# A change to a kernel

A Trainium2 kernel in Tile. Each change is traced through the code before it is run; then its result is given, and at the end why.

## The inputs

From the reference program:

~~~python
kernel_name = 'mk_seq_preln_d1_jaxref_r8_1b1e2f'
_drawn_inputs = setup_inputs
def setup_inputs(seed: int=0):
    np.random.seed(seed)
    _w = jnp.asarray
    def _L0_attn_setup():
        import jax, jax.numpy as jnp
        import numpy as np
        B, T, D = (2, 256, 128)
        H = 16
        HD = D // H
        key = jax.random.key(seed)
        ks = jax.random.split(key, 6)
        s = D ** (-0.5)
        x = jax.random.normal(ks[0], (B, T, D), dtype=jnp.float32)
        Wq = jax.random.normal(ks[1], (D, D), dtype=jnp.float32) * s
        Wk = jax.random.normal(ks[2], (D, D), dtype=jnp.float32) * s
        Wv = jax.random.normal(ks[3], (D, D), dtype=jnp.float32) * s
        Wo = jax.random.normal(ks[4], (D, D), dtype=jnp.float32) * s
        bo = jnp.zeros((D,), dtype=jnp.float32)
        return {'x': x, 'Wq': Wq, 'Wk': Wk, 'Wv': Wv, 'Wo': Wo, 'bo': bo}
    _L0_attn_in = _L0_attn_setup()
    def _L0_ffn_setup():
        import jax, jax.numpy as jnp
        import numpy as np
        TEMPERATURE = 1.0
        TOPK = 2
        key = jax.random.key(seed)
        ks = jax.random.split(key, 6)
        S, B, H, F, E = (256, 4, 128, 512, 8)
        x = jax.random.normal(ks[0], (S, B, H), dtype=jnp.float32)
        gate_w = jax.random.normal(ks[1], (E, H), dtype=jnp.float32) * (1.0 / np.sqrt(H))
        w1 = jax.random.normal(ks[2], (E, H, F), dtype=jnp.float32) * (1.0 / np.sqrt(H))
        b1 = jnp.zeros((E, F), dtype=jnp.float32)
        w2 = jax.random.normal(ks[3], (E, F, H), dtype=jnp.float32) * (1.0 / np.sqrt(F))
        b2 = jnp.zeros((E, H), dtype=jnp.float32)
        return {'x': x, 'gate_w': gate_w, 'w1': w1, 'b1': b1, 'w2': w2, 'b2': b2}
    _L0_ffn_in = _L0_ffn_setup()
    _d = {'L0_attn_x': _L0_attn_in['x'], 'L0_attn_Wq': _L0_attn_in['Wq'], 'L0_attn_Wk': _L0_attn_in['Wk'], 'L0_attn_Wv': _L0_attn_in['Wv'], 'L0_attn_Wo': _L0_attn_in['Wo'], 'L0_attn_bo': _L0_attn_in['bo'], 'L0_ffn_gate_w': _L0_ffn_in['gate_w'], 'L0_ffn_w1': _L0_ffn_in['w1'], 'L0_ffn_b1': _L0_ffn_in['b1'], 'L0_ffn_w2': _L0_ffn_in['w2'], 'L0_ffn_b2': _L0_ffn_in['b2']}
    _x0 = _d['L0_attn_x']
    _d['L0_attn_x'] = jax.random.normal(jax.random.fold_in(jax.random.key(seed), 1), (8, 512, 128), dtype=_x0.dtype)
    del _x0
    return _d
def setup_inputs(seed=0):
    import zlib
    import numpy as np
    out = dict(_drawn_inputs(seed))
    spreads = {'L0_attn_bo': (0.0, 0.1), 'L0_ffn_b1': (0.0, 0.274), 'L0_ffn_b2': (0.0, 0.1)}
    factors = {}
    for name, (base, spread) in spreads.items():
        noise = np.random.default_rng([zlib.crc32(name.encode()), seed]).standard_normal(out[name].shape)
        drawn = base * np.exp(spread * noise) if base else spread * noise
        out[name] = jnp.asarray(drawn.astype(out[name].dtype))
    for name, factor in factors.items():
        out[name] = (out[name] * factor).astype(out[name].dtype)
    return out
~~~

## The kernel

This version passes the check below. Parts that the changes do not touch are left out, as marked.

~~~python
from contextlib import ExitStack
import concourse.bass as bass
import concourse.tile as tile
from concourse import mybir
from concourse.bass import ts
from concourse.masks import make_identity, make_causal_mask
from concourse._compat import with_exitstack
F32 = mybir.dt.float32
I32 = mybir.dt.int32
BF16 = mybir.dt.bfloat16
AF = mybir.ActivationFunctionType
ALU = mybir.AluOpType
AX = mybir.AxisListType
PSUM = bass.MemoryType.PSUM
DRAM = bass.MemoryType.DRAM
P = 128
# ... lines 17 to 19 left out
def preln_attn_moe(ctx: ExitStack, tc: tile.TileContext, x, wq, wk, wv, wo, bo,
                   gate_w, w1, b1, w2, b2, out):
    nc = tc.nc
    V = nc.vector
    B, T, D = x.shape
    E, _, F = w1.shape
    H, HD = 16, 8
    NT = T // P
    G, HG = 4, 4
    NP = H // 2
    FC = F // P
    SCALE = HD ** -0.5
# ... lines 32 to 38 stand in the diff
        (((0, 1, 0), (1, 1, 2 * P)),),
    )
    T_UNITS = (
        (((0, 0, 0),), ((1, 0, 0),)),
# ... lines 43 to 55 stand in the diff
    dram = ctx.enter_context(tc.tile_pool(name="dram", bufs=2, space=DRAM))
    slots = ctx.enter_context(tc.tile_pool(name="slots", bufs=1, space=DRAM))
    ps_sc = ctx.enter_context(tc.tile_pool(name="ps_sc", bufs=4, space=PSUM))
    ps_mm = ctx.enter_context(tc.tile_pool(name="ps_mm", bufs=3, space=PSUM))
    ps_o = ctx.enter_context(tc.tile_pool(name="ps_o", bufs=1, space=PSUM))
    def load_x(b):
        t = const.tile([P, NT, D], F32, tag=f"x{b}", name=f"x_{b}")
        nc.sync.dma_start(out=t, in_=x[b].rearrange("(c p) d -> p c d", p=P))
        return t
    xt = {0: load_x(0)}
    def load_w(w, name):
        t = const.tile([P, D], F32, tag=name, name=name)
# ... lines 68 to 73 left out
    xt[1] = load_x(1)
    ident = const.tile([P, P], F32, tag="ident", name="ident")
# ... lines 76 to 85 left out
    ones = const.tile([P, E], F32, tag="ones", name="ones")
# ... lines 87 to 90 left out
    ones_bf = const.tile([P, P], BF16, tag="onesbf", name="ones_bf")
    nc.gpsimd.memset(ones_bf, 1.0)
    empty = const.tile([P, XROW], F32, tag="empty", name="empty")
# ... lines 94 to 96 left out
    def packed_buffers(k):
        q2 = const.tile([P, H, T], BF16, tag=f"q2{k}", name=f"q2{k}")
        k2 = const.tile([P, H, T], BF16, tag=f"k2{k}", name=f"k2{k}")
        nc.sync.dma_start(out=k2[KS : KS + 2], in_=ones_bf)
        q2_buf.append(q2)
        k2_buf.append(k2)
        va = const.tile([P, NT, H, VC], F32, tag=f"va{k}", name=f"va{k}")
        nc.gpsimd.memset(va[:, :, :, HD:], 1.0)
        va_buf.append(va)
        pm = const.tile([P, HG, 4, 4], F32, tag=f"pm{k}", name=f"pm{k}")
        nc.gpsimd.memset(pm, NEG)
        pm_buf.append(pm)
    packed_buffers(0)
# ... lines 110 to 128 stand in the diff
        yield -0.5
        nc.gpsimd.memset(lower_bf, 1.0)
        nc.gpsimd.affine_select(
            out=lower_bf, in_=lower_bf, pattern=[[1, P]], compare_op=ALU.is_gt,
            fill=0.0, base=0, channel_multiplier=-1,
        )
        nc.gpsimd.iota(
# ... lines 136 to 142 stand in the diff
            )
        for e in range(E):
            nc.gpsimd.memset(rev[:, :, e : e + 1], float(E - e))
        gw_raw = const.tile([E, D], F32, tag="gwraw", name="gw_raw")
# ... lines 147 to 154 stand in the diff
            nc.tensor.transpose(pt[:, :n], src, ident[:n, :n])
            nc.vector.tensor_copy(
                dst if n == E else dst.rearrange("p e c -> p (e c)"), pt[:, :n]
# ... lines 158 to 174 stand in the diff
            pieces.append((
# ... lines 176 to 184 stand in the diff
                    empty.unsqueeze(1).to_broadcast([P, m, XROW]),
                ))
# ... lines 187 to 203 stand in the diff
        )
        for c in range(NT):
            nc.vector.tensor_scalar(
# ... lines 207 to 213 stand in the diff
        xnT = work.tile([P, T], F32, tag=f"xnT{name[0]}", name=f"xnT_{name}", bufs=1)
        nc.scalar.copy(xnT, pt)
        return xn, xnT
    packed, shifted, attended, added = set(), set(), set(), set()
    def project():
        by_fours = []
        for n, w in (("wq4", wq_sb), ("wk4", wk_sb)):
            w4 = const.tile([P, D], F32, tag=n, name=n)
            nc.scalar.copy(
                w4.rearrange("k (g d h) -> k g d h", g=G, h=HG),
                w.rearrange("k (g h d) -> k g d h", g=G, h=HG),
            )
            by_fours.append(w4)
        for b in range(B):
# ... lines 228 to 235 stand in the diff
                k_parts = slots.tile([G, 3, HD, HG, T], BF16, tag="kparts", name="kparts_0")
            else:
                q_parts = dram.tile([5, HD, H, T], BF16, tag="qparts", name=f"qparts_{b}")
                k_parts = dram.tile([3, HD, H, T], BF16, tag="kparts", name=f"kparts_{b}")
            part, rest, pq = {}, {}, {}
            def dense(s, w):
                pq[s] = mm_tile(f"pq_{b}_{s}")
                if b == 0:
                    w = by_fours[s]
                nc.tensor.matmul(pq[s], lhsT=w, rhs=xnT, start=True, stop=True)
                part[s] = work.tile([P, 3, T], BF16, tag="part", name=f"part_{b}_{s}")
                nc.scalar.copy(part[s][:, 0, :], pq[s])
            def first_rest(s):
                rest[s] = work.tile([P, T], F32, tag="rest", name=f"rest_{b}_{s}")
# ... lines 250 to 334 left out
        late = []
        def transposed(b, g, nh):
            pt = mm_tile(f"nmTp_{b}_{g}").bitcast(BF16)
            nc.tensor.transpose(
                pt[:32, :P], nh.rearrange("p l n u t -> p (l n u t)"), ident_bf
            )
            nmT = small.tile([32, P], BF16, tag="nmT", name=f"nmT_{b}_{g}")
            nc.scalar.copy(nmT, pt[:32, :P])
            late.append(lambda: rows(b, g, nmT))
        def rows(b, g, nmT):
            for l in range(2):
                (nc.scalar if b == 0 else nc.sync).dma_start(
                    out=q2_buf[b % 2][KS + l : KS + l + 1, HG * g : HG * g + HG],
                    in_=nmT[16 * l : 16 * l + 16],
                )
            shifted.add((b, g, 2))
# ... lines 351 to 408 left out
    def in_order(ins):
        for last in (selects[0], indirect[0]):
            if last is not None:
                tc.add_manual_dep(
# ... lines 413 to 419 left out
    def attend():
        products, late, on = [], [], {}
# ... lines 422 to 457 left out
                on[b] = work.tile([P, NT, D], F32, tag="on", name=f"on_{b}", bufs=1)
# ... lines 459 to 491 left out
        for b in range(B):
            for g in range(G):
# ... lines 494 to 496 left out
                for i, unit in enumerate(T_UNITS):
                    pts = []
                    for pr in range(2):
# ... lines 500 to 516 left out
                        for at in ((0,), (0, 3), (0,))[i]:
# ... lines 518 to 521 left out
                            selects[0] = nc.gpsimd.affine_select(
                                out=d, in_=d, pattern=[[0, 2], [1, P]],
                                compare_op=ALU.is_ge, fill=0.0, base=0,
                                channel_multiplier=-1,
                            )
                        pts.append(pt)
                        go_on()
                    products.append(lambda b=b, g=g, pts=pts, unit=unit, i=i: product(
                        b, g, pts, unit, i == 0, i == 2))
                attended.add((b, g))
        t = B
        while products or late:
            t += 0.5 / 24
            yield t
# ... lines 536 to 555 stand in the diff
                    pl[:, c * E : (c + 1) * E], lhsT=x2T[:, ts(c, P)], rhs=gwT,
                    start=True, stop=True,
                )
            def t8(tag, dtype=F32):
                return small.tile([P, NT, E], dtype, tag=tag, name=f"{tag}_{b}", bufs=1)
            def t1(tag):
                return small.tile([P, NT], F32, tag=tag, name=f"{tag}_{b}", bufs=1)
# ... lines 563 to 579 stand in the diff
            for k in range(2):
                m = gate[:, b, k, :]
# ... lines 582 to 590 stand in the diff
                    left = t8("left")
                    V.scalar_tensor_tensor(left, f, -2.0, pb, ALU.mult, ALU.add)
                yield soon()
            sel = t8("sel", BF16)
            V.tensor_tensor(
# ... lines 596 to 601 stand in the diff
            else:
                V.tensor_copy(before[:, 0, :], carry[b - 1])
            for c in range(NT):
# ... lines 605 to 612 stand in the diff
                start=True, stop=False,
            )
            nc.tensor.matmul(
                pr[:, : NT * E], lhsT=ones_bf,
# ... lines 617 to 792 stand in the diff
                tc.declare_no_dep(
# ... lines 794 to 891 stand in the diff
        def store(left):
            while len(done) > left:
                b, c, n = done.pop(0)
                nc.sync.dma_start(
                    out=out[b].rearrange("(c p) d -> p c d", p=P)[:, c : c + n],
                    in_=xt[b][:, c : c + n],
# ... lines 898 to 905 stand in the diff
                    "p (j c d) -> p j c d", j=2, c=NT
                )
# ... lines 908 to 914 stand in the diff
                    for other in tiled[k]:
                        tc.add_manual_dep(
                            ins.ins, other.name,
                            mybir.DependencyInfo(
                                mybir.DependencyClass.Sync, mybir.DependencyReason.DATA
                            ),
# ... lines 921 to 927 stand in the diff
                            xt[b][:, c, :], y[:, j, c, :], gate[:, b, j, c : c + 1],
# ... lines 929 to 939 stand in the diff
    }
    lanes = []
    with tc.manual_schedule(engines=ORDERED):
        for gen in (setup(), project(), shifts(), attend(), route(), experts(), sums()):
            lanes.append([next(gen), len(lanes), gen])
        while lanes:
            lane = min(lanes)
            try:
                lane[0] = max(lane[0], next(lane[2]))
            except StopIteration:
                lanes.remove(lane)
# ... lines 951 to 953 left out
def kernel(**inputs):
# ... lines 955 to 961 left out
    for name in _INS:
        a = _np.ascontiguousarray(inputs[name])
        arrays[f"in_{name}_dram"] = a
        args.append(nc.dram_tensor(f"in_{name}_dram", a.shape, _mybir.dt.from_np(a.dtype), kind="ExternalInput").ap())
    for i, (shape, dtype) in enumerate(_OUTS):
        dt = _mybir.dt.from_np(_np.dtype(dtype))
        args.append(nc.dram_tensor(f"out_{i}_dram", shape, dt, kind="ExternalOutput").ap())
# ... lines 969 to 972 left out
~~~

## The check

Each version is built for the chip and then run in the instruction-level simulator with its race detector on. The run must end, and the outputs must be finite and agree with the reference within bounds. A version can fail by a data race, a semaphore race, a deadlock, NaN or inf, wrong values, a read of memory that it has not written, or a refusal by the build. The simulator fills memory that was never written with NaN and refuses most reads of bytes that still belong to an earlier tile. Tile gives a tile its slot at its first write; tiles of one tag take their slots in the order in which the code first writes them, while other ready work may be reordered; a deadlock over slots is found when the kernel is built.

## Change 1, to the kernel above

~~~diff
--- before.py
+++ after.py
@@ -32,7 +32,7 @@
     KS = 72
     LEAD = 0.55
     WARM = 40
-    XB = 4
+    XB = 3
     S_UNITS = (
         (((0, 3, 0),), ((1, 3, 0),)),
         (((0, 0, 0), (0, 2, P)), ((1, 0, 0), (1, 2, P))),
@@ -43,13 +43,24 @@
         (((0, 1, 0), (0, 3, 3 * P)), ((1, 1, 0), (1, 3, 3 * P))),
         (((0, 2, 0), (1, 2, 2 * P)),),
     )
-    GROUPS = ((0, 1, 2, 3), (4, 5, 6), (7,))
+    GROUPS = ((0, 1, 2, 3, 4, 5, 6), (7,))
     def tiles_of(n):
         return (2 * n * T + E * (P - 1)) // P
-    MAXT = max(tiles_of(len(g)) for g in GROUPS)
-    WROW = F + FC
+    def sure_tiles(n):
+        return -(-(2 * n * T - E * (P - 1)) // P)
+    STEPS = []
+    for k, b in ((0, 1), (0, 3), (0, 5), (0, 6), (1, 7)):
+        n = GROUPS[k].index(b) + 1
+        last = n == len(GROUPS[k])
+        given = sum(m for j, _, m, _ in STEPS if j == k)
+        STEPS.append((k, b, tiles_of(n) - given if last else sure_tiles(n) // 4 * 4 - given, last))
+    MAXT = max(m for _, _, m, _ in STEPS)
+    WROW = F + FC + D
     XROW = D + 2
     NTOK = max(len(g) for g in GROUPS) * T
+    NEW = 2 * P if len(GROUPS[0]) == 1 else T + P
+    ROOM = (len(GROUPS[0]) * T + P, T)
+    SPARE = E - 1
     const = ctx.enter_context(tc.tile_pool(name="const", bufs=1))
     work = ctx.enter_context(tc.tile_pool(name="work", bufs=2))
     small = ctx.enter_context(tc.tile_pool(name="small", bufs=2))
@@ -110,19 +121,19 @@
     def mm_tile(name):
         return ps_mm.tile([P, T], F32, tag="mm", name=name)
     lower_bf = const.tile([P, P], BF16, tag="lowerbf", name="lower_bf")
-    number = const.tile([1, MAXT, E], F32, tag="number", name="number")
-    slot_no = const.tile([P, MAXT], F32, tag="slotno", name="slot_no")
+    number = const.tile([P, MAXT, E], F32, tag="number", name="number")
+    place_no = const.tile([P, MAXT], F32, tag="placeno", name="place_no")
+    room = [const.tile([P, E + 1], F32, tag=f"room{k}", name=f"room{k}") for k in range(2)]
     token = const.tile([P, NT], F32, tag="token", name="token")
     gwT = const.tile([P, E], F32, tag="gwT", name="gwT")
     b1T = const.tile([P, E, FC], F32, tag="b1T", name="b1T")
     wrows = slots.tile([E, P, WROW], F32, tag="wrows", name="wrows")
     w2_sb = const.tile([P, FC * E * D], F32, tag="w2", name="w2_sb")
-    b2_sb = const.tile([3, E * D], BF16, tag="b2", name="b2_sb")
     xs, ys = [], []
-    for k, g in enumerate(GROUPS):
-        n = tiles_of(len(g))
-        xs.append(slots.tile([n * P, XROW], F32, tag=f"xs{k}", name=f"xs{k}"))
-        ys.append(slots.tile([2 * NTOK + n * P, D], F32, tag=f"ys{k}", name=f"ys{k}"))
+    for k in range(2):
+        n = E * ROOM[k] + SPARE * P
+        xs.append(slots.tile([n, XROW], F32, tag=f"xs{k}", name=f"xs{k}"))
+        ys.append(slots.tile([2 * NTOK + MAXT * P, D], F32, tag=f"ys{k}", name=f"ys{k}"))
     def setup():
         yield -0.95
         packed_buffers(1)
@@ -136,7 +147,12 @@
             number, pattern=[[1, MAXT], [0, E]], base=0, channel_multiplier=0,
             allow_small_or_imprecise_dtypes=True,
         )
-        for t in (slot_no, token):
+        for k in range(2):
+            nc.gpsimd.iota(
+                room[k], pattern=[[ROOM[k], E + 1]], base=0, channel_multiplier=0,
+                allow_small_or_imprecise_dtypes=True,
+            )
+        for t in (place_no, token):
             nc.gpsimd.iota(
                 t, pattern=[[P, t.shape[1]]], base=0, channel_multiplier=1,
                 allow_small_or_imprecise_dtypes=True,
@@ -147,8 +163,6 @@
         nc.sync.dma_start(out=gw_raw, in_=gate_w)
         b1_raw = const.tile([E * FC, P], F32, tag="b1raw", name="b1_raw")
         nc.sync.dma_start(out=b1_raw, in_=b1.rearrange("e (c f) -> (e c) f", f=P))
-        b2_raw = const.tile([E, D], F32, tag="b2raw", name="b2_raw")
-        nc.sync.dma_start(out=b2_raw, in_=b2)
         yield 0.4
         for dst, src, n in ((gwT, gw_raw, E), (b1T, b1_raw, E * FC)):
             pt = mm_tile(f"setup_{dst.name}")
@@ -158,17 +172,11 @@
             )
         yield 0.5
         nc.sync.dma_start(
-            out=wrows[:, :, F:].rearrange("e p c -> p e c"), in_=b1T
+            out=wrows[:, :, F : F + FC].rearrange("e p c -> p e c"), in_=b1T
         )
-        left = b2_raw
-        for l in range(3):
-            part = const.tile([E, D], BF16, tag=f"b2p{l}", name=f"b2p{l}")
-            V.tensor_copy(part, left)
-            nc.sync.dma_start(out=b2_sb[l : l + 1], in_=part)
-            if l < 2:
-                rest = const.tile([E, D], F32, tag=f"b2r{l}", name=f"b2r{l}")
-                V.tensor_tensor(rest, left, part, ALU.subtract)
-                left = rest
+        nc.sync.dma_start(
+            out=wrows[:, :, F + FC :], in_=b2.unsqueeze(1).to_broadcast([E, P, D])
+        )
         pieces = []
         for e in range(E):
             pieces.append((wrows[e, :, 0:F], w1[e]))
@@ -176,9 +184,9 @@
                 w2_sb.rearrange("p (c e h) -> p c e h", c=FC, e=E)[:, :, e],
                 w2[e].rearrange("(c p) h -> p c h", p=P),
             ))
-        for k in range(len(GROUPS)):
+        for k, c0 in ((0, E * ROOM[0] // P), (1, 0)):
             n = xs[k].shape[0] // P
-            for c in range(0, n, 4):
+            for c in range(c0, n, 4):
                 m = min(4, n - c)
                 pieces.append((
                     xs[k].rearrange("(c p) d -> p c d", p=P)[:, c : c + m],
@@ -187,17 +195,18 @@
         for n, (dst, src) in enumerate(pieces):
             yield 0.6 + 0.085 * n
             nc.sync.dma_start(out=dst, in_=src)
-    def layernorm_T(src, name, t):
+    def layernorm_T(src, name, t, each):
         stats = small.tile([P, NT, 6], F32, tag="stats", name=f"stats_{name}")
         mv = small.tile([P, NT, 2], F32, tag="mv", name=f"mv_{name}")
         for c in range(NT):
             nc.vector.bn_stats(stats[:, c, :], src[:, c, :])
             nc.vector.bn_aggr(mv[:, c, :], stats[:, c, :])
+            yield t[0] + each * (c + 1)
         rstd = small.tile([P, NT], F32, tag="rstd", name=f"rstd_{name}")
         ve = small.tile([P, NT], F32, tag="ve", name=f"ve_{name}")
         nc.vector.tensor_scalar(ve, mv[:, :, 1], EPS, None, ALU.add)
         nc.gpsimd.tensor_tensor(rstd, ve, mhalf, ALU.pow)
-        yield t[0]
+        yield t[1]
         xn = work.tile(
             [P, NT, D if name[0] == "a" else XROW], F32, tag=f"xn{name[0]}", name=f"xn_{name}",
             bufs=1 if name[0] == "a" else XB,
@@ -207,7 +216,9 @@
                 xn[:, c, :D], src[:, c, :], mv[:, c, 0:1], rstd[:, c : c + 1],
                 ALU.subtract, ALU.mult,
             )
-        yield t[1]
+            if c < NT - 1:
+                yield t[1] + each * (c + 1)
+        yield t[2]
         pt = mm_tile(f"xnTp_{name}")
         for c in range(NT):
             nc.tensor.transpose(pt[:, ts(c, P)], xn[:, c, :D], ident)
@@ -228,8 +239,10 @@
             yield b - 1.8
             if 0 < b < B - 1:
                 xt[b + 1] = load_x(b + 1)
-            yield b - 1.60
-            _, xnT = yield from layernorm_T(xt[b], f"a{b}", (b - 1.49, b - 1.42))
+            yield b - 1.70
+            _, xnT = yield from layernorm_T(
+                xt[b], f"a{b}", (b - 1.70, b - 1.50, b - 1.41), 0.025
+            )
             yield b - 1.36
             if b == 0:
                 q_parts = slots.tile([G, 5, HD, HG, T], BF16, tag="qparts", name="qparts_0")
@@ -536,20 +549,23 @@
             go_on()
     gate = const.tile([P, B, 2, NT], F32, tag="gate", name="gate")
     pick = const.tile([P, B, 2, NT * E], F32, tag="pick", name="pick")
-    rank = const.tile([P, B, NT * E], F32, tag="rank", name="rank")
-    xn2, carry, slot, owner, begin, scatters = {}, {}, {}, {}, {}, {}
+    xn2, carry, slot, owner, begin = {}, {}, {}, {}, {}
+    row_no, slot_no, given = {}, {}, {}
+    scatters, gathers = {}, {0: [], 1: []}
     def route():
         for b in range(B):
             group = next(g for g in GROUPS if b in g)
-            now = [b + 1.24]
-            def soon(step=0.03 if b == B - 1 else 0.035):
-                now[0] += step
+            now = [b + (1.24 if b < B - 1 else 1.14)]
+            step = 0.012 if b >= B - 2 else 0.018
+            def soon(steps=1.0, step=step):
+                now[0] += steps * step
                 return now[0]
             yield now[0]
+            t = [soon(0), soon(7), soon(4)]
             xn2[b], x2T = yield from layernorm_T(
-                xt[b], f"f{b}", (soon(0.06 if b == B - 1 else 0.09), soon())
-            )
-            yield soon()
+                xt[b], f"f{b}", t, step / 2 if b == B - 1 else step
+            )
+            yield soon(1.5)
             pl = mm_tile(f"pl_{b}")
             for c in range(NT):
                 nc.tensor.matmul(
@@ -563,17 +579,19 @@
             def wide(a):
                 return a.unsqueeze(2).to_broadcast([P, NT, E])
             lg = pl[:, : NT * E].rearrange("p (c e) -> p c e", e=E)
+            yield soon(1.5)
             mx = t1("mx")
             V.tensor_reduce(mx, lg, AX.X, ALU.max)
             ls = t8("ls")
             V.tensor_tensor(ls, lg, wide(mx), ALU.subtract)
             ex = t8("ex")
             nc.scalar.activation(ex, ls, AF.Exp)
-            yield soon()
+            yield soon(1.5)
             sm = t1("sm")
             V.tensor_reduce(sm, ex, AX.X, ALU.add)
             rs = t1("rs")
             V.reciprocal(rs, sm)
+            yield soon()
             pb = t8("pb")
             V.tensor_tensor(pb, ex, wide(rs), ALU.mult)
             left = pb
@@ -582,9 +600,11 @@
                 V.tensor_reduce(m, left, AX.X, ALU.max)
                 eq = t8(f"eq{k}")
                 V.tensor_tensor(eq, left, wide(m), ALU.is_equal)
+                yield soon()
                 V.tensor_tensor(eq, eq, rev, ALU.mult)
                 km = t1(f"km{k}")
                 V.tensor_reduce(km, eq, AX.X, ALU.max)
+                yield soon()
                 f = pick[:, b, k, :].rearrange("p (c e) -> p c e", e=E)
                 V.tensor_tensor(f, eq, wide(km), ALU.is_equal)
                 if k == 0:
@@ -596,6 +616,7 @@
                 sel.rearrange("p c e -> p (c e)"), pick[:, b, 0, :], pick[:, b, 1, :],
                 ALU.add,
             )
+            yield soon()
             before = small.tile([P, NT + 1, E], BF16, tag="before", name=f"before_{b}")
             if b == group[0]:
                 V.memset(before[:, 0, :], 0.0)
@@ -605,8 +626,10 @@
                 V.tensor_tensor(
                     before[:, c + 1, :], before[:, c, :], sel[:, c, :], ALU.add
                 )
+                if c == 1:
+                    yield soon()
             carry[b] = before[:, NT, :]
-            yield soon()
+            yield soon(1.5)
             pr = mm_tile(f"pr_{b}")
             nc.tensor.matmul(
                 pr[:, : NT * E], lhsT=lower_bf, rhs=sel.rearrange("p c e -> p (c e)"),
@@ -617,176 +640,229 @@
                 rhs=before[:, 0:NT, :].rearrange("p c e -> p (c e)"), start=False,
                 stop=True,
             )
-            V.tensor_copy(rank[:, b, :], pr[:, : NT * E])
-            if b == group[-1]:
-                yield soon()
-                yield from dispatch(GROUPS.index(group), soon)
-    def dispatch(k, soon):
-        group = GROUPS[k]
-        b0, n = group[0], len(group)
-        nt = tiles_of(n)
-        pc = mm_tile(f"pc_{k}")
-        nc.tensor.matmul(
-            pc[:, :E], lhsT=ones_bf, rhs=carry[group[-1]], start=True, stop=True
+            yield soon(1.5)
+            k = GROUPS.index(group)
+            at = t8("at")
+            V.tensor_tensor(
+                at, pr[:, : NT * E].rearrange("p (c e) -> p c e", e=E),
+                room[k][:, :E].unsqueeze(1).to_broadcast([P, NT, E]), ALU.add,
+            )
+            mine = small.tile([P, 2, NT * E], F32, tag="mine", name=f"mine_{b}", bufs=1)
+            V.tensor_tensor(
+                mine, pick[:, b],
+                at.rearrange("p c e -> p (c e)").unsqueeze(1).to_broadcast([P, 2, NT * E]),
+                ALU.mult,
+            )
+            yield soon()
+            place = small.tile([P, 2 * NT], F32, tag="place", name=f"place_{b}", bufs=1)
+            V.tensor_reduce(
+                place, mine.rearrange("p j (c e) -> p (j c) e", e=E), AX.X, ALU.add
+            )
+            slot[b] = small.tile([P, 2 * NT], I32, tag="slot", name=f"slot_{b}", bufs=XB)
+            V.tensor_copy(slot[b], place)
+            yield soon()
+            V.tensor_copy(xn2[b][:, :, D], place[:, 0:NT])
+            V.tensor_scalar(
+                xn2[b][:, :, D + 1], token, float((b - group[0]) * T), None, ALU.add
+            )
+            yield soon()
+            lanes.append([now[0], 100 + b, scatter(k, b, now[0])])
+            for s, (_, after, _, _) in enumerate(STEPS):
+                if after == b:
+                    yield from dispatch(s, soon)
+    def dispatch(s, soon):
+        k, b, m, last = STEPS[s]
+        pc = mm_tile(f"pc_{s}")
+        nc.tensor.matmul(pc[:, :E], lhsT=ones_bf, rhs=carry[b], start=True, stop=True)
+        yield soon()
+        def row(tag, dtype=F32, n=E):
+            return small.tile([P, n], dtype, tag=tag, name=f"{tag}_{s}", bufs=1)
+        def kept(tag, shape, dtype):
+            return const.tile(shape, dtype, tag=f"{tag}{s}", name=f"{tag}_{s}")
+        have = row("have", I32)
+        V.tensor_scalar(have, pc[:, :E], float(P - 1 if last else 0), None, ALU.add)
+        V.tensor_scalar(have, have, 7, None, ALU.arith_shift_right)
+        free = row("free")
+        V.tensor_copy(free, have)
+        yield soon()
+        if k in given:
+            V.tensor_tensor(free, free, given[k], ALU.subtract)
+        ends = row("ends")
+        V.tensor_tensor_scan(ends, ones, free, 0.0, ALU.mult, ALU.add)
+        first = row("first")
+        V.tensor_tensor(first, ends, free, ALU.subtract)
+        yield soon()
+        begins = row("begins", n=E + 1)
+        if k in given:
+            V.tensor_tensor(begins[:, :E], given[k], first, ALU.subtract)
+            V.scalar_tensor_tensor(
+                begins[:, :E], begins[:, :E], float(P), room[k][:, :E], ALU.mult, ALU.add
+            )
+        else:
+            V.scalar_tensor_tensor(
+                begins[:, :E], first, -float(P), room[k][:, :E], ALU.mult, ALU.add
+            )
+        V.scalar_tensor_tensor(
+            begins[:, E:], ends[:, E - 1 :], -float(P), room[k][:, E:], ALU.mult, ALU.add
         )
-        def row(tag, dtype=F32):
-            return small.tile([P, E], dtype, tag=tag, name=f"{tag}_{k}", bufs=1)
-        up = row("up", I32)
-        V.tensor_scalar(up, pc[:, :E], float(P - 1), None, ALU.add)
-        V.tensor_scalar(up, up, 7, None, ALU.arith_shift_right)
-        tiles = row("tiles")
-        V.tensor_copy(tiles, up)
-        ends = row("ends")
-        V.tensor_tensor_scan(ends, ones, tiles, 0.0, ALU.mult, ALU.add)
-        first = row("first")
-        V.tensor_tensor(first, ends, tiles, ALU.subtract)
-        V.tensor_scalar(first, first, float(P), None, ALU.mult)
-        at = small.tile([P, n * NT, E], F32, tag="at", name=f"at_{k}", bufs=1)
+        steps = row("steps")
+        V.tensor_tensor(steps, begins[:, 1:], begins[:, :E], ALU.subtract)
+        yield soon()
+        past = small.tile([P, m, E], F32, tag="past", name=f"past_{s}", bufs=1)
         V.tensor_tensor(
-            at, rank[:, b0 : b0 + n, :].rearrange("p b (c e) -> p (b c) e", e=E),
-            first.unsqueeze(1).to_broadcast([P, n * NT, E]), ALU.add,
+            past, ends.unsqueeze(1).to_broadcast([P, m, E]), number[:, :m, :], ALU.is_le
         )
-        slot[k] = small.tile([P, 2, n * NT], I32, tag="slot", name=f"slot_{k}", bufs=len(GROUPS))
+        own = row("own", n=m)
+        V.tensor_reduce(own, past, AX.X, ALU.add)
         yield soon()
-        for j in range(2):
-            mine = small.tile(
-                [P, n * NT, E], F32, tag="mine", name=f"mine_{k}_{j}", bufs=1
-            )
-            V.tensor_tensor(
-                mine.rearrange("p (b c) e -> p b (c e)", b=n),
-                at.rearrange("p (b c) e -> p b (c e)", b=n),
-                pick[:, b0 : b0 + n, j, :], ALU.mult,
-            )
-            place = small.tile(
-                [P, n * NT], F32, tag="place", name=f"place_{k}_{j}", bufs=1
-            )
-            V.tensor_reduce(place, mine, AX.X, ALU.add)
-            V.tensor_copy(slot[k][:, j, :], place)
-            if j == 0:
-                for s, b in enumerate(group):
-                    V.tensor_copy(xn2[b][:, :, D], place[:, ts(s, NT)])
-                    V.tensor_scalar(xn2[b][:, :, D + 1], token, float(s * T), None, ALU.add)
+        owner[s] = kept("owner", [1, m], I32)
+        V.tensor_scalar(owner[s], own[0:1], float(E - 1), None, ALU.min)
+        begin[s] = kept("begin", [1, m], I32)
+        V.tensor_scalar(begin[s], own[0:1], float(E - 1), float(D), ALU.min, ALU.mult)
         yield soon()
-        past = small.tile([1, nt, E], F32, tag="past", name=f"past_{k}", bufs=1)
         V.tensor_tensor(
-            past, ends[0:1].unsqueeze(1).to_broadcast([1, nt, E]), number[:, :nt, :],
-            ALU.is_le,
+            past, past, steps.unsqueeze(1).to_broadcast([P, m, E]), ALU.mult
         )
-        own = small.tile([1, nt], F32, tag="own", name=f"own_{k}", bufs=1)
-        V.tensor_reduce(own, past, AX.X, ALU.add)
-        owner[k] = small.tile([1, nt], I32, tag="owner", name=f"owner_{k}", bufs=len(GROUPS))
-        V.tensor_scalar(owner[k], own, float(E - 1), None, ALU.min)
-        begin[k] = small.tile([1, nt], I32, tag="begin", name=f"begin_{k}", bufs=len(GROUPS))
-        V.tensor_scalar(begin[k], own, float(E - 1), float(D), ALU.min, ALU.mult)
-        t = soon((0.09, 0.044, 0.037)[k])
-        lanes.append([t, 100 + k, scatter(k, t)])
-    def scatter(k, t):
-        b0, n = GROUPS[k][0], len(GROUPS[k])
+        jump = row("jump", n=m)
+        V.tensor_reduce(jump, past, AX.X, ALU.add)
+        yield soon()
+        slot_no[s] = kept("slotno", [P, m], F32)
+        V.scalar_tensor_tensor(
+            slot_no[s], jump, begins[:, 0:1], place_no[:, :m], ALU.add, ALU.add
+        )
+        row_no[s] = kept("rowno", [1, m], I32)
+        V.tensor_copy(row_no[s], slot_no[s][0:1])
+        if not last:
+            yield soon()
+            taken = row("taken")
+            V.tensor_scalar(taken, first, -1.0, float(m), ALU.mult, ALU.add)
+            V.scalar_tensor_tensor(taken, taken, 0.0, free, ALU.max, ALU.min)
+            if k in given:
+                V.tensor_tensor(given[k], given[k], taken, ALU.add)
+            else:
+                given[k] = const.tile([P, E], F32, tag=f"given{k}", name=f"given_{k}")
+                V.tensor_copy(given[k], taken)
+        if len(GROUPS[k]) > 1 and b == GROUPS[k][-2]:
+            fill = small.tile([1, E], I32, tag="fill", name=f"fill_{s}", bufs=1)
+            V.tensor_tensor(fill, pc[0:1, :E], room[k][0:1, :E], ALU.add)
+            yield soon(3)
+            _, found = nc.values_load_multi_w_load_instructions(
+                fill, engines=[mybir.EngineType.SP],
+                min_val=0, max_val=E * ROOM[k] - NEW,
+                skip_runtime_bounds_check_because="an expert has room for all tokens",
+            )
+            for e in range(E):
+                nc.sync.dma_start(
+                    out=xs[k][bass.ds(found[e], NEW)].rearrange("(p a) d -> p a d", p=P),
+                    in_=empty.unsqueeze(1).to_broadcast([P, NEW // P, XROW]),
+                )
+    def scatter(k, b, t):
         sent = []
-        for i in range(n * NT):
-            if i > 0:
-                t += (0.09, 0.044, 0.037)[k]
-                yield t
+        for i in range(NT):
             for j in range(2):
                 ins = nc.gpsimd.indirect_dma_start(
                     out=xs[k],
                     out_offset=bass.IndirectOffsetOnAxis(
-                        ap=slot[k][:, j, i : i + 1], axis=0
+                        ap=slot[b][:, j * NT + i : j * NT + i + 1], axis=0
                     ),
-                    in_=xn2[b0 + i // NT][:, i % NT, :], in_offset=None,
+                    in_=xn2[b][:, i, :], in_offset=None,
                 )
                 in_order(ins)
-                for other in sent:
+                for other in sent + [a for o in GROUPS[k] if o < b for a in scatters[o]]:
                     tc.declare_no_dep(
                         ins.ins, other, reason="every token and choice has its own slot"
                     )
+                for other in gathers[k]:
+                    tc.declare_no_dep(
+                        ins.ins, other, reason="no slot of a tile given out is written"
+                    )
                 sent.append(ins.ins)
-        scatters[k] = sent
+                if (i, j) != (NT - 1, 1):
+                    t += 0.03 if b >= B - 2 else 0.055
+                    yield t
+        scatters[b] = sent
     tiled = {}
-    def when(k, i):
-        t0, pace = TILES_AT[k]
+    def when(s, i):
+        t0, pace = TILES_AT[s]
         return t0 + pace * i
     def experts():
-        tiles = [(k, i) for k, g in enumerate(GROUPS) for i in range(tiles_of(len(g)))]
+        tiles = [(s, i) for s, step in enumerate(STEPS) for i in range(step[2])]
         wt, yo, at, xg, to = {}, {}, {}, {}, {}
         spare_q = q2_buf[0].rearrange("p h t -> p (h t)").bitcast(F32)
         spare_k = k2_buf[0].rearrange("p h t -> p (h t)").bitcast(F32)
         WTS, XGS = H * T // 2 // WROW, H * T // 2 // (4 * XROW)
-        fetched = [0, 0]
-        def ahead(k):
-            return 3 if k == 0 else WTS - 1
-        def behind(k):
-            return 1 if k == 0 else 2
+        fetched = [0, 0, 0]
+        def quad(s, i):
+            first = i - i % 4
+            return first, min(4, STEPS[s][2] - first)
+        def after(s, i):
+            return when(s, quad(s, i)[0]) >= B
+        def ahead(s, i):
+            return WTS - 2 if after(s, i) else 3
+        def behind(s, i):
+            return 2 if after(s, i) else 1
         def fetch_to(n):
             while fetched[0] < min(n, len(tiles)):
-                k, i = tiles[fetched[0]]
-                if k not in owner:
+                s, i = tiles[fetched[0]]
+                if s not in owner:
                     return
-                e = nc.sync.value_load(owner[k][0:1, i : i + 1], min_val=0, max_val=E - 1)
-                if k == 0:
-                    wt[k, i] = work.tile(
-                        [P, WROW], F32, tag="wt", name=f"wt_{k}_{i}", bufs=4
+                e = nc.sync.value_load(owner[s][0:1, i : i + 1], min_val=0, max_val=E - 1)
+                if after(s, i):
+                    wt[s, i] = spare_q[:, ts(fetched[1] % WTS, WROW)]
+                    fetched[1] += 1
+                else:
+                    wt[s, i] = work.tile(
+                        [P, WROW], F32, tag="wt", name=f"wt_{s}_{i}", bufs=5
                     )
-                else:
-                    wt[k, i] = spare_q[:, ts(fetched[1] % WTS, WROW)]
-                    fetched[1] += 1
                 fetched[0] += 1
                 nc.sync.dma_start(
-                    out=wt[k, i],
+                    out=wt[s, i],
                     in_=wrows[bass.ds(e, 1)].rearrange("o p w -> p (o w)"),
                 )
-        def quad(k, i):
-            first = i - i % 4
-            return first, min(4, tiles_of(len(GROUPS[k])) - first)
-        def rows(first, m):
-            return slice(first * P, (first + m) * P)
-        def second(k, i, hT):
-            first, m = quad(k, i)
+        def second(s, i, hT):
+            first, m = quad(s, i)
             if i == first:
-                yo[k, first] = work.tile([P, 4, D], F32, tag="yo", name=f"yo_{k}_{i}")
-            py = mm_tile(f"py_{k}_{i}")[:, :D]
-            nc.tensor.matmul(
-                py, lhsT=ones_bf[0:3, :], rhs=b2_sb[:, bass.ds(at[k, i], D)],
-                start=True, stop=False,
-            )
+                yo[s, first] = work.tile([P, 4, D], F32, tag="yo", name=f"yo_{s}_{i}")
+            py = mm_tile(f"py_{s}_{i}")[:, :D]
             for c in range(FC):
                 nc.tensor.matmul(
-                    py, lhsT=hT[:, c, :], rhs=w2_sb[:, bass.ds(at[k, i] + c * E * D, D)],
-                    start=False, stop=(c == FC - 1),
-                )
-            if k == 0:
-                nc.vector.tensor_copy(yo[k, first][:, i - first, :], py)
-            else:
-                nc.scalar.copy(yo[k, first][:, i - first, :], py)
+                    py, lhsT=hT[:, c, :], rhs=w2_sb[:, bass.ds(at[s, i] + c * E * D, D)],
+                    start=(c == 0), stop=(c == FC - 1),
+                )
+            V.tensor_tensor(
+                yo[s, first][:, i - first, :], py, wt[s, i][:, F + FC :], ALU.add
+            )
         sent = {k: [] for k in range(len(GROUPS))}
-        def store(k, i):
-            first, m = quad(k, i)
+        def store(s, i):
+            k, b, _, last = STEPS[s]
+            first, m = quad(s, i)
             if i == first:
-                x = xg[k, first]
-                other = small.tile([P, 4], F32, tag="other", name=f"other_{k}_{i}")
+                x = xg[s, first]
+                other = small.tile([P, 4], F32, tag="other", name=f"other_{s}_{i}")
                 V.tensor_tensor(
-                    other[:, :m], x[:, :m, D], slot_no[:, first : first + m],
+                    other[:, :m], x[:, :m, D], slot_no[s][:, first : first + m],
                     ALU.not_equal,
                 )
-                goal = small.tile([P, 4], F32, tag="goal", name=f"goal_{k}_{i}")
+                goal = small.tile([P, 4], F32, tag="goal", name=f"goal_{s}_{i}")
                 V.scalar_tensor_tensor(
                     goal[:, :m], other[:, :m], float(NTOK), x[:, :m, D + 1],
                     ALU.mult, ALU.add,
                 )
-                gap = small.tile([P, 4], F32, tag="gap", name=f"gap_{k}_{i}")
-                V.scalar_tensor_tensor(
-                    gap[:, :m], x[:, :m, D], 0.0, slot_no[:, first : first + m],
-                    ALU.is_lt, ALU.mult,
-                )
-                V.tensor_tensor(goal[:, :m], goal[:, :m], gap[:, :m], ALU.add)
-                to[k, first] = small.tile([P, 4], I32, tag="to", name=f"to_{k}_{i}", bufs=3)
-                V.tensor_copy(to[k, first][:, :m], goal[:, :m])
+                if last:
+                    gap = small.tile([P, 4], F32, tag="gap", name=f"gap_{s}_{i}")
+                    V.scalar_tensor_tensor(
+                        gap[:, :m], x[:, :m, D], 0.0, place_no[:, first : first + m],
+                        ALU.is_lt, ALU.mult,
+                    )
+                    V.tensor_tensor(goal[:, :m], goal[:, :m], gap[:, :m], ALU.add)
+                to[s, first] = small.tile([P, 4], I32, tag="to", name=f"to_{s}_{i}", bufs=3)
+                V.tensor_copy(to[s, first][:, :m], goal[:, :m])
             ins = nc.gpsimd.indirect_dma_start(
                 out=ys[k],
                 out_offset=bass.IndirectOffsetOnAxis(
-                    ap=to[k, first][:, i - first : i - first + 1], axis=0
+                    ap=to[s, first][:, i - first : i - first + 1], axis=0
                 ),
-                in_=yo[k, first][:, i - first, :], in_offset=None,
+                in_=yo[s, first][:, i - first, :], in_offset=None,
             )
             in_order(ins)
             for other in sent[k]:
@@ -794,98 +870,113 @@
                     ins.ins, other, reason="every slot has its own row, or one nobody reads"
                 )
             sent[k].append(ins.ins)
-            if i == tiles_of(len(GROUPS[k])) - 1:
+            if last and i == STEPS[s][2] - 1:
                 tiled[k] = sent[k]
-        def gather(k, i):
-            first, m = quad(k, i)
-            if k == 0:
-                t = work.tile([P, 4, XROW], F32, tag="xg", name=f"xg_{k}_{i}")
+        def gather(s, i):
+            k, b, _, last = STEPS[s]
+            first, m = quad(s, i)
+            if after(s, i):
+                q = len([a for a in xg if after(*a)]) % XGS
+                t = spare_k[:, ts(q, 4 * XROW)].rearrange("p (a d) -> p a d", a=4)
             else:
-                q = len([a for a in xg if a[0] > 0]) % XGS
-                t = spare_k[:, ts(q, 4 * XROW)].rearrange("p (a d) -> p a d", a=4)
-            xg[k, i] = t
-            ins = nc.sync.dma_start(
-                out=t[:, :m, :],
-                in_=xs[k][rows(first, m)].rearrange("(a p) d -> p a d", p=P),
-            )
-            for other in scatters[k]:
-                tc.add_manual_dep(
-                    ins.ins, other.name,
-                    mybir.DependencyInfo(
-                        mybir.DependencyClass.Sync, mybir.DependencyReason.DATA
-                    ),
-                    reason="rows of any scatter may stand here",
-                )
-        def transposed(k, i):
-            first, m = quad(k, i)
+                t = work.tile([P, 4, XROW], F32, tag="xg", name=f"xg_{s}_{i}")
+            xg[s, i] = t
             _, found = nc.values_load_multi_w_load_instructions(
-                begin[k][0:1, first : first + m], engines=[mybir.EngineType.PE],
+                row_no[s][0:1, first : first + m], engines=[mybir.EngineType.SP],
+                min_val=0, max_val=E * ROOM[k] + SPARE * P - P,
+                skip_runtime_bounds_check_because="the first slot of a tile",
+            )
+            for j in range(m):
+                ins = nc.sync.dma_start(
+                    out=t[:, j, :], in_=xs[k][bass.ds(found[j], P)]
+                )
+                for o in GROUPS[k]:
+                    for other in scatters.get(o, ()):
+                        if o > b:
+                            tc.declare_no_dep(
+                                ins.ins, other, reason="no slot of a tile given out is written"
+                            )
+                        else:
+                            tc.add_manual_dep(
+                                ins.ins, other.name,
+                                mybir.DependencyInfo(
+                                    mybir.DependencyClass.Sync, mybir.DependencyReason.DATA
+                                ),
+                                reason="rows of any scatter may stand here",
+                            )
+                gathers[k].append(ins.ins)
+        def transposed(s, i):
+            first, m = quad(s, i)
+            _, found = nc.values_load_multi_w_load_instructions(
+                begin[s][0:1, first : first + m], engines=[mybir.EngineType.PE],
                 min_val=0, max_val=(E - 1) * D,
                 skip_runtime_bounds_check_because="a count, and its maximum is clamped",
             )
             for j in range(m):
-                at[k, first + j] = found[j]
-            pt = mm_tile(f"xgTp_{k}_{i}")
+                at[s, first + j] = found[j]
+            pt = mm_tile(f"xgTp_{s}_{i}")
             for j in range(m):
-                nc.tensor.transpose(pt[:, ts(j, P)], xg[k, i][:, j, :D], ident)
-            t = work.tile([P, T], F32, tag="xgT", name=f"xgT_{k}_{i}")
+                nc.tensor.transpose(pt[:, ts(j, P)], xg[s, i][:, j, :D], ident)
+            t = work.tile([P, T], F32, tag="xgT", name=f"xgT_{s}_{i}")
             nc.scalar.copy(t[:, : m * P], pt[:, : m * P])
             return t
-        quads = [(k, i) for k, i in tiles if quad(k, i)[0] == i]
-        yield when(0, -4)
+        quads = [(s, i) for s, i in tiles if quad(s, i)[0] == i]
+        yield when(0, -2)
         fetch_to(3)
         gather(0, 0)
         yield when(0, 0.8)
         nxt = transposed(0, 0)
         late = []
-        for n, (k, i) in enumerate(tiles):
-            first, m = quad(k, i)
+        for n, (s, i) in enumerate(tiles):
+            first, m = quad(s, i)
             if i == first:
                 xgT = nxt
-                q = quads.index((k, i))
-                follow = quads[q + 1 : q + 2 + (k > 0)]
-            yield when(k, i + 1)
-            if k == 0:
-                ph = mm_tile(f"ph_{k}_{i}")
-                hT = work.tile([P, FC, P], F32, tag="hT", name=f"hT_{k}_{i}")
+                q = quads.index((s, i))
+                follow = quads[q + 1 : q + 2 + after(s, i)]
+            yield when(s, i + 1)
+            if after(s, i):
+                ph = ps_sc.tile([P, T], F32, tag="sc", name=f"ph_{s}_{i}")
+                hT = work.tile([P, 2, T], F32, tag="pt", name=f"hT_{s}_{i}", bufs=6)
+                hT = hT[:, 0, :].rearrange("p (c t) -> p c t", c=FC)
             else:
-                ph = ps_sc.tile([P, T], F32, tag="sc", name=f"ph_{k}_{i}")
-                hT = work.tile([P, 2, T], F32, tag="pt", name=f"hT_{k}_{i}", bufs=6)
-                hT = hT[:, 0, :].rearrange("p (c t) -> p c t", c=FC)
+                ph = mm_tile(f"ph_{s}_{i}")
+                hT = work.tile([P, FC, P], F32, tag="hT", name=f"hT_{s}_{i}")
             for c in range(FC):
                 nc.tensor.matmul(
-                    ph[:, ts(c, P)], lhsT=wt[k, i][:, ts(c, P)],
+                    ph[:, ts(c, P)], lhsT=wt[s, i][:, ts(c, P)],
                     rhs=xgT[:, ts(i - first, P)], start=True, stop=True,
                 )
             for c in range(FC):
-                bias = wt[k, i][:, F + c : F + c + 1]
-                if k > 0 or n % 2 == 0:
+                bias = wt[s, i][:, F + c : F + c + 1]
+                if c < FC - 1 if after(s, i) else n % 2 == 0:
                     nc.scalar.activation(hT[:, c, :], ph[:, ts(c, P)], AF.Relu, bias=bias)
                 else:
                     nc.vector.tensor_scalar(
                         hT[:, c, :], ph[:, ts(c, P)], bias, 0.0, ALU.add, ALU.max
                     )
-            yield when(k, i + 1.4)
-            ready = late[: max(0, len(late) + 1 - behind(k))]
+            yield when(s, i + 1.4)
+            ready = late[: max(0, len(late) + 1 - behind(s, i))]
             del late[: len(ready)]
             for part in ready:
                 second(*part)
-            yield when(k, i + 1.7)
+            yield when(s, i + 1.7)
             for part in ready:
                 store(*part[:2])
-            late.append((k, i, hT))
-            fetch_to(n + 1 + ahead(k))
+            late.append((s, i, hT))
+            fetch_to(n + 1 + ahead(s, i))
             if follow:
                 if i == first:
                     for at_quad in follow:
-                        if at_quad not in xg:
+                        if at_quad not in xg and at_quad[0] in row_no:
                             gather(*at_quad)
                 if i == first + min(2, m - 1):
+                    if follow[0] not in xg:
+                        gather(*follow[0])
                     nxt = transposed(*follow[0])
         for part in late:
-            yield when(k, i + 2)
+            yield when(s, i + 2)
             second(*part)
-            yield when(k, i + 2.2)
+            yield when(s, i + 2.2)
             store(*part[:2])
     def sums():
         t, done = 0, []
@@ -898,8 +989,9 @@
                 )
         for k, group in enumerate(GROUPS):
             last = k == len(GROUPS) - 1
-            t = max(t, when(k, tiles_of(len(group)) + (4 if last else 7)))
-            for s, b in enumerate(group):
+            s, m = [(s, step[2]) for s, step in enumerate(STEPS) if step[0] == k][-1]
+            t = max(t, when(s, m + 4))
+            for n, b in enumerate(group):
                 yield t
                 spare = q2_buf[1].rearrange("p h t -> p (h t)").bitcast(F32)
                 y = spare[:, ts(b % 4, 2 * NT * D)].rearrange(
@@ -908,7 +1000,7 @@
                 for j in range(2):
                     ins = (nc.scalar if last and j else nc.sync).dma_start(
                         out=y[:, j],
-                        in_=ys[k][j * NTOK + s * T : j * NTOK + (s + 1) * T].rearrange(
+                        in_=ys[k][j * NTOK + n * T : j * NTOK + (n + 1) * T].rearrange(
                             "(c p) d -> p c d", p=P
                         ),
                     )
@@ -921,7 +1013,7 @@
                             reason="a row may come from any tile",
                         )
                 for c in range(NT):
-                    t += 0.05
+                    t += 0.05 if last else 0.014
                     yield t
                     for j in range(2):
                         V.scalar_tensor_tensor(
@@ -929,11 +1021,11 @@
                             xt[b][:, c, :], ALU.mult, ALU.add,
                         )
                     store(0)
-                    n = NT // 2 if b == B - 1 else NT
-                    if (c + 1) % n == 0:
-                        done.append((b, c + 1 - n, n))
+                    m = NT // 2 if b == B - 1 else NT
+                    if (c + 1) % m == 0:
+                        done.append((b, c + 1 - m, m))
         store(0)
-    TILES_AT = ((6.35, 0.05), (8.35, 0.03), (9.29, 0.03))
+    TILES_AT = ((3.4, 0.24), (5.4, 0.12), (7.5, 0.055), (8.4, 0.03), (9.1, 0.03))
     ORDERED = {
         mybir.EngineType.PE, mybir.EngineType.Activation, mybir.EngineType.DVE,
         mybir.EngineType.SP,
~~~

### Trace

1. The diff in order.
 - Constants: XB 4→3, new GROUPS, STEPS, WROW, ROOM and NEW.
 - Tiles: `number`, `place_no` and `room` are resized or added; `b2_sb` goes. `xs`/`ys` take new shapes.
 - Setup: the b2 rows move into `wrows`, and xs[0] is pre-filled only from chunk `c0`.
 - `layernorm_T` gains yields.
 - `route` computes slots per batch and appends a scatter lane per batch.
 - `dispatch` runs per step, and a `fill` DMA is added.
 - `gather`, `second`, `store` and `experts` are re-indexed by step and `scatter` by batch, `sums` takes its start time from the steps, with `declare_no_dep` between scatters and gathers.
 - `TILES_AT` is new.

2. Constants, with B=8, T=512, P=128, E=8, D=128.
 - `sure_tiles(2)` = ceil(1032/128) = 9, cut to 8. For n=4 it is 25, cut to 24; for n=6 it is 41, cut to 40. `tiles_of(7)` = 63 and `tiles_of(1)` = 15.
 - STEPS therefore gives 8, 16, 16, 23 and 15 tiles; MAXT=23.
 - ROOM=(3712, 512), so xs[0] has 29696+896 = 30592 rows.
 - At least 56 tiles of group 0 are real, so at most 7 are spare, which SPARE=7 holds. Group 1 has at least 8 real of 15, again 7.

3. Does the slot arithmetic agree with the tables? For owner e, `slot_no` = begins[0] + (begins[e]−begins[0]) + 128·i + p = room[e] + 128·(given[e]−first[e]+i) + p. For owner 8 it is 29696 + 128·(i−ends) + p, inside the spare rows. `taken` is clamped between 0 and `free`. All values stay below 2^24, so fp32 is exact. The arithmetic holds.

4. Which rows of xs[0] are written before use? The pieces start at `c0` = 8·3712/128 = 232, so expert regions are not pre-filled. `fill`, after b=5, writes 640 rows from room[e]+count. Its maximum start is 25984+3072 = 29056 = `E * ROOM[k] - NEW`, and 3072+640 = 3712 ends at the region's end. The last tile ends below count+512+128, so step 3 is covered. Steps 0 to 2 have only scatters to write their rows.

5. Is the weight row legal? WROW = 512+4+128 = 644, and b1 goes to `F : F + FC`, b2 to `F + FC :`. `second` adds `py` (PSUM) and `wt` (SBUF) on the Vector engine: one PSUM tensor input, as the Trainium skill's PSUM page allows. The matmul chain starts at `c == 0`, so dropping the bias matmul leaves no stale accumulation.

6. Does `row_no[0]` exist when `gather(0, 0)` uses it? For b=1 route starts at 2.24 with step 0.018.
 - Up to the scatter lane: 7+4 (layernorm) + 1.5+1.5+1.5+1 + 6 (choice loop) + 1 + 1 + 1.5+1.5 + 1+1+1 = 30.5 steps, giving 2.789.
 - `dispatch(0)` takes 7 more yields before `slot_no` and `row_no`, giving 2.915.
 - `experts` first yields `when(0, -2)` = 3.4 − 0.48 = 2.92.
 So `row_no` and `owner` are there, by 0.005.

7. Are all scatters of batch 1 emitted before that gather? The lane is `lanes.append([now[0], 100 + b, scatter(k, b, now[0])])`, starting at 2.789. Each following scatter comes after `t += 0.03 if b >= B - 2 else 0.055`; b=1 takes 0.055. The eight run at 2.789, 2.844, 2.899, 2.954, 3.009, 3.064, 3.119 and 3.174. At 2.92 only three are emitted: (0,0), (0,1), (1,0). The rest of chunk 1 and all of chunks 2 and 3 come after the gather in code order.

8. What orders the gather after the other five? `scatters[b] = sent` runs only after the eighth, so `scatters.get(1, ())` is empty at 2.92 and the manual edges come from batch 0 alone. Automatic tracking cannot make a read wait for writes not yet traced. When the later scatters are traced, `for other in gathers[k]` calls `tc.declare_no_dep` with "no slot of a tile given out is written", so even their write-after-read edge is dropped. The gather is issued from SP and the scatters from Pool; the Trainium skill's DMA page says nothing orders DMAs across the engines, and only the completion semaphore gives an order. No wait exists between them.

9. Do the bytes overlap? Step 0 gives out tiles counted from `carry[1]`, which covers all four chunks of batch 1. Two batches give 2048 selections over 8 experts, about 256 each. The first quad is the first four full tiles of the lowest experts. A second full tile, rows 128 to 255 of an expert, takes its rows from batch 1 in chunk order, and its tail comes from chunks 2 and 3. The reason string is true for scatters of batches after b, but not for batch 1 itself. Those rows are read while unordered scatters write them, and they have had no earlier write.

10. Other steps.
 - Step 1 gathers first at `when(0, 7.7)` = 5.248; batch 3's scatters end at 4.789+0.385 = 5.174, complete.
 - Step 2 gathers at `when(1, 13.7)` = 7.044; batch 5's scatters run 6.789 to 7.174, with five of eight emitted, so the same gap recurs.
 - Step 3 gathers at about 8.25 against 7.816, and step 4 at about 8.931 against 8.716; both are complete.

11. Remaining places. `xn2` and `slot` have 3 buffers, and scatters of b end well before b+3 writes; no cycle appears. Route for b=7 starts 0.1 earlier, at 8.14; the lines that finish attention for that batch are left out, so this is not decided. The SBUF total cannot be formed.

12. Weighing. The gap of steps 7 to 9 follows from printed numbers and recurs in step 2. Depending on timing the first quad also reads unwritten NaN rows, which would show as E or G. The more direct fault is the DRAM read and write of xs[0] with no edge, its only automatic edge explicitly removed. The forecast is a data race between `gather(0, 0)` and the late scatters of batch 1.

Verdict before the run: it fails with a data race (chance of passing: 12 in 100).

### Result

The version failed with a data race.

~~~text
RaceCondition: Single-core race (core 0)
READ(xs0_134) without proper synchronization with prior op WRITE(xs0_134) that updates DMASW3_49 to 32, but this READ only waited on DMASW3_49 >= 16. Both are SDMA packets (numbered per (queue, engine) ring, over the whole run, in the order their producers registered them): prior is packet #11 on SWDGE queue 0 (qPoolDynamic) engine 0; current is packets on HWDGE queue of SP (qSPDynamicHW) engines 0,1,2,3,4,5,6,7,8,9,10,11,12,13,14,15 (#138 on engine 0): different DMA queues, and nothing but a waited semaphore orders packets across queues. Remedy: wait the earlier DMA's semaphore before issuing [cut]
Prior Instruction I-2611 :  PL DMACopy wait:S[DMASW3_49]>=16 out=[dt.float32@xs0_134_set:[[130, 30592], [1, 130]]] in=[dt.float32@xn_f1_2073_set+130:[[520, 128], [1, 130]], dt.int32@slot_1_2384_set+5:[[8, 128], [1, 1]], R[Pool_last_index_2609]] queue=qPoolDynamic mode=Copy oob_is_err=True cce_op=AluOpType.bypass single_packet=False ant_dge_precooked=False  update:S[DMASW3_49]+=16
Current Instruction I-2576 :  SP DMACopy wait:S[DMAHW2_49]>=320 out=[dt.float32@xg_0_0_2564_set+260:[[520, 128], [1, 130]], R64[SP_bcreg0_lo:SP_bcreg0_hi]] in=[dt.float32@xs0_134_set:R[SP_tmp_12781][[130, 128], [1, 130]], R64[SP_bcreg0_lo:SP_bcreg0_hi]] queue=qSPDynamicHW mode=Copy oob_is_err=True cce_op=AluOpType.bypass single_packet=False ant_dge_precooked=True  update:S[DMAHW2_49]+=16
~~~

## Trying a fix

Steps 7 and 8 found this. READ I-2576 fills `xg_0_0` at +260, so j=2 of `gather(0, 0)`, at 2.92. WRITE I-2611 takes `xn_f1` at +130 and `slot_1` at +5: scatter (1, 1), at 2.954. Step 10's gap before step 2 needs the same cure.

~~~diff
--- before.py
+++ after.py
@@ -924,4 +924,5 @@
         yield when(0, -2)
         fetch_to(3)
+        yield when(0, -0.8)
         gather(0, 0)
         yield when(0, 0.8)
@@ -968,5 +969,8 @@
                 if i == first:
                     for at_quad in follow:
-                        if at_quad not in xg and at_quad[0] in row_no:
+                        if (
+                            at_quad not in xg and at_quad[0] in row_no
+                            and STEPS[at_quad[0]][1] in scatters
+                        ):
                             gather(*at_quad)
                 if i == first + min(2, m - 1):
~~~

`gather(0, 0)` now comes at 3.208, after batch 1's last scatter at 3.174, so `scatters[1]` supplies all eight edges. At 7.044 `gather(2, 0)` is put off to the fallback at 7.284, after 7.174. No tile is added, and the first weight fetches stay in place. The risk is a second race, perhaps around `fill` or the dropped edges to later batches, that the first one hid. A pass is more likely than not. Chance of passing: 72 in 100.

The patched version passed the check.

The pass confirms the first hunk for the reported race, and the patch cures it: each needed scatter is in `scatters` before its read is traced. It was not run on a chip. The second hunk was not tested alone. `gather(0, 0)` and the fallback `gather(*follow[0])` still rest on printed times, the first by 0.034; a membership check belongs at both.

## Why change 1 failed

Here the hand-added edges name only instructions already in `scatters` when the gather is traced. The change records a batch in `scatters` when its last scatter is written, but a gather needs only that `row_no` exists, and `scatters.get(o, ())` takes a missing batch for an empty one.

Before the change, `scatters[k]` held the whole group and a missing entry would have raised an error; no edge against gathers was dropped. The edge that `gathers[k]` now drops would only have put the write after the read.

A chip is exposed: by the skill's DMA page, only a waited completion semaphore orders such DMAs, so the gather can read rows not yet landed. This was not run on a chip.

The trace in hindsight. The forecast was right. Step 7 decided it, by counting how many of batch 1's scatters are traced before 2.92, and step 8 found the missing edges; both hold.

Recounted: 30.5 steps of 0.018 give 2.789, seven more give 2.915, and `when(1, 13.7)` = 7.044 falls after five scatters of batch 5. No message showed that recurrence in step 2, since the run stopped at the first race. In the patched version that gather comes at 7.284, after 7.174.

The pass bears out the slot arithmetic of steps 3 and 4 for the inputs that were run. Whether the failing version would also have read NaN, as step 12 supposes, stays open. Step 9's picture of about 256 rows per expert is an estimate, and step 11's attention timing rested on left-out lines.

To carry over. When ordering edges are added by hand from a list that a generator fills at its end, check, by the printed times or by a test in the code, that the list holds every write the reader needs before that reader is traced, whether or not automatic edges are dropped; `.get(o, ())` hides the gap.
